# A change to a kernel

A Trainium2 kernel in Tile. Each change is traced through the code before it is run; then its result is given, and at the end why.

## The inputs

From the reference program:

~~~python
kernel_name = 'mk_prb_d1_jaxref_r4_b4dbb0'
~~~

The reference program's inputs, by name, type and shape:

~~~text
L0_attn_x: float32 [2, 1024, 512]
L0_attn_Wq: float32 [512, 512]
L0_attn_bq: float32 [512]
L0_attn_Wk: float32 [128, 512]
L0_attn_bk: float32 [128]
L0_attn_Wv: float32 [128, 512]
L0_attn_bv: float32 [128]
L0_attn_Wo: float32 [512, 512]
L0_attn_bo: float32 [512]
L0_attn_qn_w: float32 [32]
L0_attn_kn_w: float32 [32]
L0_attn_scale: float32 []
L0_ffn_W_gate: float32 [16, 512]
L0_ffn_W_qkv: float32 [1536, 512]
~~~

## The kernel

This version passes the check below. Parts that the changes do not touch are left out, as marked.

~~~python
import math
from contextlib import ExitStack
import concourse.bass as bass
import concourse.tile as tile
from concourse import mybir
from concourse._compat import with_exitstack
from concourse.masks import make_identity
F32 = mybir.dt.float32
F32R = mybir.dt.float32r
I32 = mybir.dt.int32
AF = mybir.ActivationFunctionType
ALU = mybir.AluOpType
AX = mybir.AxisListType
PSUM = bass.MemoryType.PSUM
DRAM = bass.MemoryType.DRAM
B, S, D = 2, 1024, 512
H, KV, HD = 16, 4, 32
NA = 784
WIN = 64
NBLK = B * S // 128
LN_EPS = 1e-5
RMS_EPS = 1e-8
MASK_FILL = -10000.0
INV_SQRT_HD = 1.0 / math.sqrt(HD)
SCORE_LIMIT = 60.0
VALUE_LIMIT = 1e6
ORDER = [1, 3, 0, 2]
class Fused:
    def __init__(self, ctx, tc, a):
        self.ctx, self.tc, self.nc, self.a = ctx, tc, tc.nc, a
    def constants(self):
        nc, tc, a = self.nc, self.tc, self.a
        k = self.k = self.ctx.enter_context(tc.tile_pool(name="keep", bufs=1))
        self.dr = self.ctx.enter_context(tc.tile_pool(name="dram", bufs=1, space=DRAM))
        self.ident = k.tile([128, 128], F32, name="ident")
        make_identity(nc, self.ident)
        self.ones = k.tile([128, 128], F32, name="ones")
        nc.gpsimd.memset(self.ones, 1.0)
        self.ecol = k.tile([128, 4, 8, 4], F32, name="ecol")
        nc.gpsimd.memset(self.ecol, 0.0)
        for c in range(4):
            nc.gpsimd.memset(self.ecol[:, c, :, c : c + 1], 1.0)
        self.sel = k.tile([128, 4, 128], F32R, name="sel")
        with tc.tile_pool(name="tmp", bufs=1) as tmp:
            selz = tmp.tile([128, 4, 128], F32, name="selz")
            nc.gpsimd.memset(selz, 0.0)
            nc.gpsimd.affine_select(
                selz.rearrange("p c (t j) -> p c t j", t=4),
                selz.rearrange("p c (t j) -> p c t j", t=4),
                pattern=[[-1, 4], [-32, 4], [0, 32]],
                compare_op=ALU.not_equal,
                fill=1.0,
                base=0,
                channel_multiplier=1,
            )
            nc.gpsimd.tensor_copy(self.sel, selz)
        self.hrev = k.tile([128, 16], F32, name="hrev")
        for h in range(H):
            nc.gpsimd.memset(self.hrev[:, h : h + 1], float(H - h))
        self.kf = k.tile([96, B * S], F32R, name="kf")
        self.kvf = k.tile([128, NBLK, 2, HD], F32, name="kvf")
        self.va = k.tile([128, NBLK, KV * HD], F32, name="va")
        self.vs = k.tile([128, NBLK, KV * HD], F32, name="vs")
        self.qs0 = k.tile([96, 4, 512], F32R, name="qs0")
        self.early, self.nstack = {}, 0
        self.bo = k.tile([128, D], F32, name="bo")
        self.flag = k.tile([1, 1], I32, name="flag")
        self.qa = [self.dr.tile([(H + KV) * HD, B * S], F32, name=f"qa_{s}") for s in "hl"]
        self.qf = [self.dr.tile([H * HD, B * S], F32, name=f"qf_{s}") for s in "hl"]
    def split(self, h, l, x, eng):
        self.nc.scalar.copy(h, x)
        eng.tensor_tensor(l, x, h.bitcast(F32), ALU.subtract)
    def newton_rsqrt(self, pool, out, v, shape, name):
        nc = self.nc
        t = pool.tile(shape, F32, name=f"{name}_t")
        y = pool.tile(shape, F32, name=f"{name}_y")
        nc.scalar.activation(t, v, AF.Ln)
        nc.scalar.activation(y, t, AF.Exp, scale=-0.5)
        nc.vector.scalar_tensor_tensor(t, v, -0.5, y, ALU.mult, ALU.mult)
        nc.vector.tensor_tensor(t, t, y, ALU.mult)
        nc.vector.scalar_tensor_tensor(out, t, 1.5, y, ALU.add, ALU.mult)
    def projections(self):
        nc, tc, a = self.nc, self.tc, self.a
        nc.scalar.preload_act_table_set("natural_log_exp_and_others")
        with ExitStack() as c:
            w = c.enter_context(tc.tile_pool(name="wts", bufs=1))
            self.p = c.enter_context(tc.tile_pool(name="work", bufs=2))
            self.ps = c.enter_context(tc.tile_pool(name="ps", bufs=3, space=PSUM))
            self.pt = c.enter_context(tc.tile_pool(name="pt", bufs=2, space=PSUM))
# ... lines 90 to 98 left out
            for g in range(4):
# ... lines 100 to 110 left out
                for t in range(4):
                    self.ffn_kv(g, t, (0,) if last else (0, 1))
                    self.norm_qk(g, t)
                if g == 0:
# ... lines 115 to 127 left out
                self.transposes_qk(g, 4)
            self.early[ORDER[0], 0] = self.ffn_stack(ORDER[0], 0)
            for t in range(4):
                self.ffn_kv(3, t, (1,))
    def weights(self, pool, stage, name, n, eng, tag="sel"):
        h = pool.tile([128, 4, n], F32R, bufs=1, name=f"{name}_h")
        l = pool.tile([128, 4, n], F32R, bufs=1, name=f"{name}_l")
        for kc in range(4):
            raw = stage.tile([128, n], F32, tag=tag, bufs=5 if tag == "pf" else 2, name=f"{name}_r{kc}")
            self.nc.sync.dma_start(raw, self.a[name][kc * 128 : (kc + 1) * 128, :])
            self.split(h[:, kc, :], l[:, kc, :], raw, eng)
        return h, l
    def small_tables(self, w):
        nc, a = self.nc, self.a
        self.ba = w.tile([128, 768], F32, name="ba")
        nc.scalar.dma_start(self.ba, a["ba"].partition_broadcast(128))
        nc.scalar.dma_start(self.bo, a["bo"].partition_broadcast(128))
        qk = w.tile([128, 65], F32, name="qkw")
        nc.scalar.dma_start(qk, a["qks"].partition_broadcast(128))
        cs = w.tile([128, 2, 8, HD], F32, name="cs")
        nc.scalar.dma_start(cs, a["cs"])
        wv = w.tile([128, 2, 2, HD], F32, name="wv")
        nc.gpsimd.tensor_copy(wv[:, 0, 0, :], qk[:, 0:32])
        nc.gpsimd.tensor_scalar(wv[:, 1, 0, :], qk[:, 32:64], qk[:, 64:65], None, ALU.mult)
        for i in range(2):
            for e in range(2):
                nc.gpsimd.tensor_copy(wv[:, i, 1, e::2], wv[:, i, 0, 1 - e :: 2])
        self.rt = w.tile([128, 2, 2, 8, HD], F32, name="rt")
        for i in range(2):
            for j in range(2):
                nc.gpsimd.tensor_tensor(
                    self.rt[:, i, j],
                    cs[:, j],
# ... lines 161 to 163 left out
        pr = w.tile([128, 2, HD], F32, name="prw")
        nc.vector.tensor_tensor(pr, wv[:, :, 0, :], wv[:, :, 0, :], ALU.mult)
        nc.vector.tensor_tensor(pr, pr[:, :, :], pr[:, :, :], ALU.max)
        pm = w.tile([128, 2, HD // 2], F32, name="pmw")
        nc.vector.tensor_tensor(pm, pr[:, :, 0::2], pr[:, :, 1::2], ALU.max)
        pp = w.tile([128, HD // 2], F32, name="ppw")
        nc.vector.tensor_tensor(pp, pm[:, 0, :], pm[:, 1, :], ALU.mult)
        self.bnd = w.tile([128, 8], F32, name="bnd")
# ... lines 172 to 175 left out
        self.kmax = w.tile([128, NBLK], F32, name="kmax")
    def load_x(self, g):
        nc, a = self.nc, self.a
        self.xg[g] = []
        for t in range(4 * g, 4 * g + 4):
            xg = self.p.tile([128, D], F32, tag="xg", bufs=4, name=f"xg{t}")
            nc.sync.dma_start(xg, a["x"][t * 128 : (t + 1) * 128, :])
            self.xg[g].append(xg)
    def ln(self, g, batches=((0, 1, 2, 3),)):
        nc, p = self.nc, self.p
        xg = self.xg[g]
        for ts in batches:
            n = len(ts)
            st = p.tile([128, 4, 6], F32, name="bst")
            mv = p.tile([128, 4, 2], F32, name="mv")
            var = p.tile([128, 4], F32, name="var")
            rs = p.tile([128, 4], F32, name="rs")
# ... lines 193 to 201 left out
    def transposes_x(self, g):
        nc = self.nc
        xh = self.p.tile([128, 4, 512], F32R, tag="xh", name=f"xh{g}")
        xl = self.p.tile([128, 4, 512], F32R, tag="xl", name=f"xl{g}")
        for t in range(4):
            ps = self.pt.tile([128, 4, 128], F32, tag="tr", name=f"xt{g}_{t}")
# ... lines 208 to 214 left out
        self.xt[g] = (xh, xl)
    def product(self, out, terms):
        n = len(terms)
        for i, (lhs, rhs) in enumerate(terms):
            self.nc.tensor.matmul(out, lhsT=lhs, rhs=rhs, start=i == 0, stop=i == n - 1)
    def token_terms(self, g, t, wts, lo, n):
        xh, xl = self.xt[g]
        wh, wl = wts
        sl = slice(t * 128, (t + 1) * 128)
        r = []
        for kc in range(4):
            r += [
                (xh[:, kc, sl], wh[:, kc, lo : lo + n]),
                (xh[:, kc, sl], wl[:, kc, lo : lo + n]),
                (xl[:, kc, sl], wh[:, kc, lo : lo + n]),
            ]
        return r
    def qkv(self, g, t):
        nc, p = self.nc, self.p
        if t == 0:
            self.gl = p.tile([128, 4, H], F32, tag="gl", name=f"gl{g}")
            self.ss = p.tile([128, 4, 20], F32, tag="ss", name=f"ss{g}")
            self.qk = {}
        ps = self.ps.tile([128, 1024], F32, tag="pj", name=f"qkv{g}_{t}")
        self.product(ps[:, 0:512], self.token_terms(g, t, self.wa, 0, 512))
        self.product(ps[:, 512:NA], self.token_terms(g, t, self.wa, 512, NA - 512))
        qk = p.tile([128, 20, HD], F32, tag="qk", bufs=4, name=f"qk{g}_{t}")
# ... lines 242 to 248 left out
        sq = p.tile([128, 20, HD], F32, tag="sq", bufs=1, name=f"sq{g}_{t}")
        nc.scalar.activation(sq, qk, AF.Square)
        nc.vector.tensor_reduce(self.ss[:, t, :], sq, AX.X, ALU.add)
    def shift_v(self, g):
        nc = self.nc
        b0 = 4 * g + (0 if g % 2 else 1)
        b1 = 4 * g + 4
        nc.scalar.dma_start(self.vs[0:64, b0:b1], self.va[64:128, b0 - 1 : b1 - 1])
        nc.scalar.dma_start(self.vs[64:128, b0:b1], self.va[0:64, b0:b1])
    def rope(self, g, t):
# ... lines 259 to 261 left out
        ta = p.tile([128, 20, HD], F32, tag="ta", bufs=1, name=f"ta{g}_{t}")
        tb = p.tile([128, 20, HD], F32, tag="tb", bufs=1, name=f"tb{g}_{t}")
        for i, lo, n in ((0, 0, H), (1, H, KV)):
            hs = slice(lo, lo + n)
            def tab(j, sl):
                v = self.rt[:, i, j, pos, sl]
                return v.unsqueeze(1).broadcast_to([128, n, v.shape[-1]])
# ... lines 269 to 274 left out
    def rms(self, g):
        nc, p = self.nc, self.p
        v = p.tile([128, 4, 20], F32, name="rmv")
        self.rr = p.tile([128, 4, 20], F32, tag="rr", name=f"rr{g}")
        nc.vector.tensor_scalar(v, self.ss, 1.0 / HD, RMS_EPS, ALU.mult, ALU.add)
        self.newton_rsqrt(p, self.rr, v, [128, 4, 20], "rm")
    def norm_qk(self, g, t):
        qk = self.qk[t]
        self.nc.vector.tensor_tensor(
            qk, qk, self.rr[:, t, :].unsqueeze(2).broadcast_to([128, 20, HD]), ALU.mult
        )
    def gate(self, g):
        nc, p = self.nc, self.p
        sh = [128, 4, H]
        def bc(v):
            return v.unsqueeze(2).broadcast_to(sh)
        m = p.tile([128, 4], F32, name="gm")
        s = p.tile([128, 4], F32, name="gs")
        e = p.tile(sh, F32, name="ge")
        q = p.tile(sh, F32, name="gq")
        self.oh = p.tile([128, 4, 2, H], F32, tag="oh", name=f"oh{g}")
# ... lines 296 to 307 left out
    def ffn_kv(self, g, t, parts=(0, 1)):
        nc, p = self.nc, self.p
        i0, n = parts[0], len(parts)
        ps = self.ps.tile([128, 1024], F32, tag="pj", name=f"fkv{g}_{t}_{i0}")
        for j, i in enumerate(parts):
            self.product(ps[:, j * 512 : (j + 1) * 512], self.token_terms(g, t, self.wkv, i * 512, 512))
        tmp = p.tile([128, 2, H, HD], F32, tag="sel", bufs=2, name=f"ftmp{g}_{t}_{i0}")
# ... lines 315 to 323 left out
    def k_stack(self, g):
        nc, p = self.nc, self.p
        ks = p.tile([128, 4, 3, HD], F32, tag="ks", bufs=1, name=f"ks{g}")
# ... lines 327 to 330 left out
        sq = p.tile([128, 4, HD], F32, name="ksq")
        nc.vector.tensor_tensor(sq, src, src, ALU.mult)
        nc.vector.tensor_reduce(self.kmax[:, 4 * g : 4 * g + 4], sq, AX.X, ALU.add)
        ps = self.pt.tile([128, 512], F32, tag="tr", name=f"kst{g}")
# ... lines 335 to 339 left out
    def ffn_q(self, g, hc):
# ... lines 341 to 343 left out
        ps = self.ps.tile([128, 2, 512], F32, tag="pj", name=f"fq{g}_{hc}")
# ... lines 345 to 355 left out
    def stage_out(self, ps, dst, hc, n, g):
        nc = self.nc
        for i in range(n):
            h = self.p.tile([128, 512], F32R, tag="soh", name=f"soh{g}_{hc}_{i}")
            l = self.p.tile([128, 512], F32R, tag="sol", name=f"sol{g}_{hc}_{i}")
            self.split(h, l, ps[:, i, :], nc.vector)
            r, t = slice((hc + i) * 128, (hc + i + 1) * 128), slice(g * 512, (g + 1) * 512)
            nc.sync.dma_start(dst[0][r, t], h.bitcast(F32))
            nc.sync.dma_start(dst[1][r, t], l.bitcast(F32))
    def transposes_qk(self, g, hc):
        nc = self.nc
        n = 2 if hc < 4 else 1
        ps = self.ps.tile([128, 2, 512], F32, tag="pj", name=f"tqk{g}_{hc}")
        for i in range(n):
            for t in range(4):
                nc.tensor.transpose(
                    ps[:, i, t * 128 : (t + 1) * 128],
                    self.qk[t].rearrange("p h d -> p (h d)")[:, (hc + i) * 128 : (hc + i + 1) * 128],
                    self.ident,
                )
        self.stage_out(ps[:, :n, :], self.qa, hc, n, g)
    def q_bound(self):
        nc, p = self.nc, self.p
        wh, wl = self.wq
        acc = p.tile([128, 4, H], F32, name="qb")
        for kc in range(4):
            t = p.tile([128, H, HD], F32, tag="sq", bufs=1, name=f"qbt{kc}")
# ... lines 383 to 386 left out
        ps = self.pt.tile([128, 512], F32, tag="tr", name="qbp")
        for kc in range(4):
# ... lines 389 to 393 left out
    def v_bound(self):
        nc, b = self.nc, self.bnd
        t = self.p.tile([128, 4], F32, name="vb")
        for i, (lo, src) in enumerate(((640, self.wa), (512, self.wkv))):
            w = src[0][:, :, lo : lo + (512 if i else 128)].bitcast(F32)
            nc.vector.tensor_reduce(t[:, 0:1], w, AX.XY, ALU.max)
            nc.vector.tensor_reduce(t[:, 1:2], w, AX.XY, ALU.min)
            nc.vector.tensor_scalar(t[:, 1:2], t[:, 1:2], -1.0, None, ALU.mult)
            nc.vector.tensor_tensor(t[:, 0:1], t[:, 0:1], t[:, 1:2], ALU.max)
            nc.vector.tensor_scalar(b[:, 3 + i : 4 + i], t[:, 0:1], D / VALUE_LIMIT, None, ALU.mult)
        bv = self.ba[:, 640:768]
        nc.vector.tensor_reduce(t[:, 0:1], bv, AX.X, ALU.max)
        nc.vector.tensor_reduce(t[:, 1:2], bv, AX.X, ALU.min)
        nc.vector.tensor_scalar(t[:, 1:2], t[:, 1:2], -1.0, None, ALU.mult)
        nc.vector.tensor_tensor(t[:, 0:1], t[:, 0:1], t[:, 1:2], ALU.max)
        nc.vector.scalar_tensor_tensor(b[:, 3:4], t[:, 0:1], 1.0 / VALUE_LIMIT, b[:, 3:4], ALU.mult, ALU.add)
    def decide(self):
        nc, p = self.nc, self.p
# ... lines 412 to 415 left out
        r = p.tile([128, 1], F32, name="bmax")
        nc.vector.tensor_reduce(r, b[:, 0:5], AX.X, ALU.max)
        ps = self.pt.tile([128, 512], F32, tag="tr", name="bmp")
        nc.tensor.transpose(ps[:1, :128], r, self.ident)
        m = p.tile([1, 1], F32, name="bmm")
        nc.vector.tensor_reduce(m, ps[:1, :128], AX.X, ALU.max)
        nc.vector.tensor_scalar(self.flag, m, 0.98, None, ALU.is_le)
    def fast(self):
        nc, tc, a = self.nc, self.tc, self.a
        with ExitStack() as c:
            self.f = c.enter_context(tc.tile_pool(name="f", reuse_waits="tile", bufs=2))
            self.fsc = c.enter_context(tc.tile_pool(name="fsc", reuse_waits="tile", bufs=3, space=PSUM))
            self.fnu = c.enter_context(tc.tile_pool(name="fnu", reuse_waits="tile", bufs=2, space=PSUM))
            self.fmi = c.enter_context(tc.tile_pool(name="fmi", reuse_waits="tile", bufs=1, space=PSUM))
            self.wo_h, self.wo_l = self.weights(self.f, self.f, "wo", D, nc.gpsimd, "pf")
            self.res, self.ys = {}, {}
            order = ORDER
            attn = [u for s in order for u in self.attn_units(s)]
            ffn = [u for s in order for u in self.ffn_units(s)]
            na, nf = len(attn), len(ffn)
            mix = []
            ia = 0
            for i, u in enumerate(ffn):
                mix.append(u)
                want = min(na, int((i + 1) * na / (0.8 * nf)))
                while ia < want:
                    mix.append(attn[ia])
                    ia += 1
            self.delayed = {}
            self.now = 0
            LAG = 2
            for i, u in enumerate(mix):
                self.now = i
                u[0]()
                for fn in self.delayed.pop(i, []):
                    fn()
                self.later(LAG, u[1])
            while self.delayed:
                self.now = min(self.delayed)
                for fn in self.delayed.pop(self.now):
                    fn()
    def later(self, n, fn):
        self.delayed.setdefault(self.now + n, []).append(fn)
    def load_stack(self, dst, src, rows, cols, order):
        for i, s in enumerate(order):
            self.nc.sync.dma_start(
                dst[i * 32 : (i + 1) * 32].bitcast(F32),
                src[s][rows, cols].rearrange("(h d) t -> d h t", d=HD),
            )
    def attn_units(self, s):
        return [self.attn_unit(s, *divmod(s, 2), c, u) for c in range(KV) for u in range(2)]
    def attn_unit(self, s, b, half, c, u):
        nc, f = self.nc, self.f
        box = {}
        head = half == 0 and u == 0
        def front():
            qs, ka = self.attn_stacks(s, c, u)
            pa = f.tile([128, 4, 4, 64], F32, tag="pa", bufs=3, name=f"pa{s}_{c}_{u}")
            for n in range(4):
                if n % 2 == 0:
                    sc = self.fsc.tile([128, 2, 256], F32, tag="sc", name=f"sa{s}_{c}_{u}_{n}")
                q0 = (4 * u + n) * 64
                k0 = max(0, q0 - (0 if half else 64))
                nc.tensor.matmul(
                    sc[:, n % 2, :].rearrange("p (h q) -> p h q", h=4),
                    lhsT=ka[:, 0, k0 : k0 + 128],
                    rhs=qs[:, :, n * 64 : n * 64 + 64],
                    start=True,
                    stop=True,
                )
                if n % 2:
                    nc.scalar.activation(
                        pa[:, n - 1 : n + 1].rearrange("p n h q -> p (n h q)"),
                        sc.rearrange("p n k -> p (n k)"),
                        AF.Exp,
                    )
            lo = 1 if head else 0
            m = pa[:, lo:].rearrange("p n h q -> p (n h) q")
            for sign, base in ((1, 64), (-1, 0)):
                nc.gpsimd.affine_select(
                    m, m, pattern=[[0, 16 - 4 * lo], [sign, 64]], compare_op=ALU.is_ge,
                    fill=0.0, base=base, channel_multiplier=-sign,
                )
            if head:
                nc.gpsimd.affine_select(
                    pa[:, 0], pa[:, 0], pattern=[[0, 4], [1, 64]], compare_op=ALU.is_ge,
                    fill=0.0, base=0, channel_multiplier=-1,
                )
            box["pa"] = pa
        def back():
            pa = box["pa"]
            if u == 0:
                self.numa = self.fnu.tile([128, 512], F32, tag="nu", name=f"na{s}_{c}")
                if c == 0:
                    self.dena = self.fmi.tile([128, 512], F32, tag="den", name=f"da{s}")
            for n in range(4):
                q0 = (4 * u + n) * 64
                blk = b * 8 + half * 4 + q0 // 128
                v = self.va if n % 2 or q0 + half == 0 else self.vs
                for t in range(4):
                    nc.tensor.matmul(
                        self.numa[32 * t : 32 * t + 32, q0 : q0 + 64],
                        lhsT=v[:, blk, c * 32 : c * 32 + 32],
                        rhs=pa[:, n, t, :],
                        start=True,
                        stop=True,
                        skip_group_check=True,
                    )
            for t in range(4):
                nc.tensor.matmul(
                    self.dena[32 * t : 32 * t + 32, u * 256 : u * 256 + 256].rearrange(
                        "p (n q) -> p n q", n=4
                    ),
                    lhsT=self.ecol[:, c].rearrange("p a b -> p (a b)"),
                    rhs=pa[:, :, t, :],
                    start=c == 0 and u == 0,
                    stop=c == KV - 1 and u == 1,
                    skip_group_check=True,
                )
            if u == 1:
                nt = f.tile([128, 512], F32, tag="nta", bufs=4, name=f"nta{s}_{c}")
                nc.scalar.copy(nt, self.numa)
                if c == 0:
                    self.nta = []
                self.nta.append(nt)
                if c == KV - 1:
                    self.attn_end(s, self.dena, self.nta)
        return front, back
    def attn_stacks(self, s, c, u):
        f = self.f
        qs = f.tile([96, 4, 256], F32R, tag="qsa", bufs=3, name=f"qsa{s}_{c}_{u}")
        q0 = s * 512 + u * 256
        self.load_stack(qs, self.qa, slice(c * 128, (c + 1) * 128), slice(q0, q0 + 256), (0, 0, 1))
        if u == 0:
            k0, k1 = s * 512 - (64 if s % 2 else 0), s * 512 + 512
            ka = f.tile([96, 1, 576], F32R, tag="ka", name=f"ka{s}_{c}")
            self.load_stack(
                ka[:, :, : k1 - k0], self.qa, slice((H + c) * HD, (H + c + 1) * HD), slice(k0, k1), (0, 1, 0)
            )
            self.ka = ka
        return qs, self.ka
    def ffn_stack(self, s, c):
        if (s, c) in self.early:
            return self.early.pop((s, c))
        self.nstack += 1
        if self.nstack % 2:
            qs = self.qs0
        else:
            qs = self.f.tile([96, 4, 512], F32R, tag="qsf", bufs=1, name=f"qsf{s}_{c}")
        self.load_stack(
            qs, self.qf, slice(c * 128, (c + 1) * 128), slice(s * 512, (s + 1) * 512), (0, 0, 1)
        )
        return qs
    def attn_end(self, s, den, nta):
        nc, f = self.nc, self.f
        rec = f.tile([128, 512], F32, tag="pf", bufs=5, name=f"rec{s}")
        rh = f.tile([128, 512], F32R, tag="rh", bufs=1, name=f"rh{s}")
        rl = f.tile([128, 512], F32R, tag="rl", bufs=1, name=f"rl{s}")
        nc.vector.reciprocal(rec, den)
        self.split(rh, rl, rec, nc.vector)
        ath = f.tile([128, 4, 512], F32R, tag="ath", bufs=1, name=f"ath{s}")
        atl = f.tile([128, 4, 512], F32R, tag="atl", bufs=1, name=f"atl{s}")
        def scale(c):
            bc = self.fmi.tile([128, 512], F32, tag="mi", bufs=2, name=f"bc{s}_{c}")
            nc.tensor.matmul(bc, lhsT=self.sel[:, c, :], rhs=rh, start=True, stop=False)
            nc.tensor.matmul(bc, lhsT=self.sel[:, c, :], rhs=rl, start=False, stop=True)
            nc.vector.tensor_tensor(nta[c], nta[c], bc, ALU.mult)
            self.split(ath[:, c, :], atl[:, c, :], nta[c], nc.vector)
        def oproj(t):
            po = self.fmi.tile([128, 512], F32, tag="mi", bufs=2, name=f"po{s}_{t}")
            sl = slice(t * 128, (t + 1) * 128)
            terms = []
            for c in range(4):
                terms += [
                    (ath[:, c, sl], self.wo_h[:, c, :]),
                    (ath[:, c, sl], self.wo_l[:, c, :]),
                    (atl[:, c, sl], self.wo_h[:, c, :]),
                ]
            self.product(po, terms)
            r = f.tile([128, D], F32, tag="res", bufs=6, name=f"res{s}_{t}")
            row = (s * 4 + t) * 128
            nc.sync.dma_start(r, self.a["x"][row : row + 128, :])
            nc.gpsimd.tensor_tensor(r, r, self.bo, ALU.add)
            nc.vector.tensor_tensor(r, r, po, ALU.add)
            self.res[s * 4 + t] = r
            self.finish(s * 4 + t)
        for c in range(4):
            self.later(1 + c, lambda c=c: scale(c))
        for t in range(4):
            self.later(8 + 2 * t, lambda t=t: oproj(t))
    def ffn_units(self, s):
        b, qc = divmod(s, 2)
        return [
            self.ffn_unit(s, b, qc, c, kb, kb == 0, kb == 4 * qc + 3)
            for c in range(4)
            for kb in range(4 * qc + 4)
        ]
    def ffn_unit(self, s, b, qc, c, kb, first, last):
        nc, f = self.nc, self.f
        blk = b * 8 + kb
        q0 = max(0, kb - 4 * qc) * 128
        n = 512 - q0
        box = {}
        def front():
            if first:
                self.qsf = self.ffn_stack(s, c)
                pf = f.tile([128, 4, 512], F32, tag="acc", bufs=5, name=f"acc{s}_{c}")
                pf = [pf[:, 0:2], pf[:, 2:4]]
            else:
                pf = [
                    f.tile([128, 2, 512], F32, tag="pf", bufs=5, name=f"pf{s}_{c}_{kb}_{i}") for i in range(2)
                ]
            qs = self.qsf
            for i in range(2):
                for j in range(2):
                    sc = self.fsc.tile([128, 512], F32, tag="sc", name=f"sf{s}_{c}_{kb}_{i}_{j}")
                    nc.tensor.matmul(
                        sc[:, 0:n],
                        lhsT=self.kf[:, blk * 128 : blk * 128 + 128],
                        rhs=qs[:, 2 * i + j, q0:512],
                        start=True,
                        stop=True,
                    )
                    nc.scalar.activation(pf[i][:, j, q0:512], sc[:, 0:n], AF.Exp, scale=INV_SQRT_HD)
                if kb >= 4 * qc:
                    nc.gpsimd.affine_select(
                        pf[i][:, :, q0 : q0 + 128], pf[i][:, :, q0 : q0 + 128],
                        pattern=[[0, 2], [1, 128]],
                        compare_op=ALU.is_ge, fill=0.0, base=0, channel_multiplier=-1,
                    )
            box["p"] = pf
        def back():
            pf = box["p"]
            if first:
                self.numf = self.fnu.tile([128, 512], F32, tag="nu", name=f"nf{s}_{c}")
                self.acc = pf
            else:
                for i in range(2):
                    nc.vector.tensor_tensor(
                        self.acc[i][:, :, q0:512], self.acc[i][:, :, q0:512], pf[i][:, :, q0:512], ALU.add
                    )
            for t in range(4):
                nc.tensor.matmul(
                    self.numf[32 * t : 32 * t + 32, q0:512],
                    lhsT=self.kvf[:, blk, 1, :],
                    rhs=pf[t // 2][:, t % 2, q0:512],
                    start=first,
                    stop=last,
                    skip_group_check=True,
                )
            if last:
                nt = f.tile([128, 512], F32, tag="ntf", bufs=4, name=f"ntf{s}_{c}")
                nc.scalar.copy(nt, self.numf)
                if c == 0:
                    self.ntf = []
                self.ntf.append((nt, self.acc))
                if c == 3:
                    self.ffn_end(s, self.ntf)
        return front, back
    def ffn_end(self, s, ntf):
        nc, f = self.nc, self.f
        box = {}
        def den():
            dn = self.fmi.tile([128, 512], F32, tag="mi", bufs=2, name=f"df{s}")
            for c in range(4):
                for t in range(4):
                    nc.tensor.matmul(
                        dn[32 * t : 32 * t + 32, :],
                        lhsT=self.ecol[:, c].rearrange("p a b -> p (a b)"),
                        rhs=ntf[c][1][t // 2][:, t % 2, :],
                        start=c == 0,
                        stop=c == 3,
                        skip_group_check=True,
                    )
            ds = f.tile([128, 512], F32, tag="pf", bufs=5, name=f"dnf{s}")
            nc.scalar.copy(ds, dn)
            box["ds"] = ds
        def rec():
            dt = self.fmi.tile([128, 4, 128], F32, tag="mi", bufs=2, name=f"dt{s}")
            for t in range(4):
                nc.tensor.transpose(dt[:, t, :], box["ds"][:, t * 128 : (t + 1) * 128], self.ident)
            r = f.tile([128, 4, 4, 4], F32, tag="rdf", name=f"rdf{s}")
            for t in range(4):
                nc.vector.reciprocal(
                    r[:, t], dt[:, t, :].rearrange("p (t j) -> p j t", j=32)[:, 0:4, :]
                )
            box["r"] = r
        def outp(t):
            yp = self.fmi.tile([128, 512], F32, tag="mi", bufs=2, name=f"yp{s}_{t}")
            for c in range(4):
                nc.tensor.transpose(
                    yp[:, c * 128 : (c + 1) * 128], ntf[c][0][:, t * 128 : (t + 1) * 128], self.ident
                )
            y = f.tile([128, H, HD], F32, tag="y", bufs=2, name=f"y{s}_{t}")
            nc.vector.tensor_tensor(
                y, yp.rearrange("p (h d) -> p h d", d=HD),
                box["r"][:, t].rearrange("p c t -> p (c t)").unsqueeze(2).broadcast_to([128, H, HD]),
                ALU.mult,
            )
            self.ys[s * 4 + t] = y
            self.finish(s * 4 + t)
        self.later(1, den)
        self.later(2, rec)
        for t in range(4):
            self.later(3 + t // 2, lambda t=t: outp(t))
    def finish(self, blk):
        if blk in self.ys and blk in self.res:
            nc = self.nc
            y, r = self.ys.pop(blk), self.res.pop(blk)
            yf = y.rearrange("p h d -> p (h d)")
            nc.vector.tensor_tensor(yf, yf, r, ALU.add)
            nc.sync.dma_start(self.a["out"][blk * 128 : (blk + 1) * 128, :], yf)
    def general(self):
        nc, tc, a = self.nc, self.tc, self.a
        N = B * S
        with ExitStack() as c:
            dr = c.enter_context(tc.tile_pool(name="gdram", bufs=1, space=DRAM))
            wp = c.enter_context(tc.tile_pool(name="gw", bufs=1))
            g = self.g = c.enter_context(tc.tile_pool(name="g", bufs=2))
            self.gps = c.enter_context(tc.tile_pool(name="gps", bufs=2, space=PSUM))
            self.gpo = c.enter_context(tc.tile_pool(name="gpo", bufs=2, space=PSUM))
            wo_h, wo_l = self.weights(wp, g, "wo", D, nc.vector)
            v_d = dr.tile([N, KV * HD], F32, name="v_d")
            nc.sync.dma_start(v_d.rearrange("(n p) d -> p n d", p=128), self.va)
            kv_d = dr.tile([N, 2, HD], F32, name="kv_d")
            nc.sync.dma_start(kv_d.rearrange("(n p) i d -> p n i d", p=128), self.kvf)
            kf_d = dr.tile([96, N], F32, name="kf_d")
            nc.sync.dma_start(kf_d, self.kf.bitcast(F32))
            o_d = [dr.tile([N, D], F32, name=f"o_d{i}") for i in range(2)]
            for kind in range(2):
                q_d = (self.qa, self.qf)[kind]
                with tc.For_i(0, B, 1) as b, tc.For_i(0, KV, 1) as cc:
                    qs = g.tile([96, 4, S], F32R, tag="gq", bufs=1, name=f"gq{kind}")
                    ks = g.tile([96, S], F32R, tag="gk", name=f"gk{kind}")
                    vs = g.tile([128, 8, HD], F32, tag="gv", name=f"gv{kind}")
                    cols = bass.ds(b * S, S)
                    self.load_stack(qs, q_d, bass.ds(cc * 128, 128), cols, (0, 0, 1))
                    if kind == 0:
                        for i, j in enumerate((0, 1, 0)):
                            nc.sync.dma_start(
                                ks[i * 32 : (i + 1) * 32].bitcast(F32),
                                self.qa[j][bass.ds(cc * HD + H * HD, HD), cols],
                            )
                        nc.sync.dma_start(
# ... lines 760 to 767 left out
                    for qb in range(8):
                        o = g.tile([128, 128], F32, tag="go", name=f"go{kind}_{qb}")
# ... lines 770 to 774 left out
            with tc.For_i(0, NBLK, 1) as n:
                rows = bass.ds(n * 128, 128)
                ao = g.tile([128, D], F32, tag="gao", name="gao")
                fo = g.tile([128, D], F32, tag="gfo", name="gfo")
                x = g.tile([128, D], F32, tag="gx", name="gx")
# ... lines 780 to 782 left out
                ps = self.gps.tile([128, 4, 128], F32, tag="gt", name="gat")
                for c4 in range(4):
                    nc.tensor.transpose(ps[:, c4, :], ao[:, c4 * 128 : (c4 + 1) * 128], self.ident)
                ah = g.tile([128, 4, 128], F32R, tag="gah", name="gah")
                al = g.tile([128, 4, 128], F32R, tag="gal", name="gal")
                self.split(ah, al, ps, nc.vector)
                po = self.gpo.tile([128, 512], F32, tag="gpo", name="gpo")
# ... lines 790 to 801 left out
    def general_head(self, kind, qb, t, qs, ks, vs, o):
        nc, g = self.nc, self.g
        sc = self.gps.tile([128, 2, 512], F32, tag="gsc", bufs=1, name=f"gsc{kind}_{qb}_{t}")
# ... lines 805 to 812 left out
        e = g.tile([128, S], F32, tag="ge", name=f"ge{kind}_{qb}_{t}")
# ... lines 814 to 825 left out
        m = g.tile([128, 1], F32, tag="gm", name=f"gm{kind}_{qb}_{t}")
# ... lines 827 to 831 left out
        et = g.tile([128, 8, 128], F32, tag="get", name=f"get{kind}_{qb}_{t}")
        for i in range(2):
            ps = self.gps.tile([128, 4, 128], F32, tag="gt", name=f"gt{kind}_{qb}_{t}_{i}")
# ... lines 835 to 838 left out
        pv = self.gpo.tile([128, 512], F32, tag="gpo", name=f"gpv{kind}_{qb}_{t}")
# ... lines 840 to 843 left out
def fused_kernel(ctx: ExitStack, tc: tile.TileContext, **a):
    m = Fused(ctx, tc, a)
    m.constants()
    m.projections()
    fits = tc.nc.values_load(m.flag[0:1, 0:1], min_val=0, max_val=1)
    with tc.If(fits == 1) as cmp:
        m.fast()
    with cmp.Else():
        m.general()
# ... lines 853 to 873 left out
def kernel(**inputs):
# ... lines 875 to 879 left out
    aps = {
        k: nc.dram_tensor(f"in_{k}", v.shape, mybir.dt.from_np(v.dtype), kind="ExternalInput").ap()
        for k, v in arrays.items()
    }
    aps["out"] = nc.dram_tensor("out_y", (B * S, D), F32, kind="ExternalOutput").ap()
# ... lines 885 to 889 left out
~~~

## The check

Each version is built for the chip and then run in the instruction-level simulator with its race detector on. The run must end, and the outputs must be finite and agree with the reference within bounds. A version can fail by a data race, a semaphore race, a deadlock, NaN or inf, wrong values, a read of memory that it has not written, or a refusal by the build. The simulator fills memory that was never written with NaN and refuses most reads of bytes that still belong to an earlier tile. Tile gives a tile its slot at its first write; tiles of one tag take their slots in the order in which the code first writes them, while other ready work may be reordered; a deadlock over slots is found when the kernel is built.

## Change 1, to the kernel above

~~~diff
--- before.py
+++ after.py
@@ -25,6 +25,8 @@
 SCORE_LIMIT = 60.0
 VALUE_LIMIT = 1e6
 ORDER = [1, 3, 0, 2]
+LAG = 2
+PF = 5
 class Fused:
     def __init__(self, ctx, tc, a):
         self.ctx, self.tc, self.nc, self.a = ctx, tc, tc.nc, a
@@ -133,7 +135,7 @@
         h = pool.tile([128, 4, n], F32R, bufs=1, name=f"{name}_h")
         l = pool.tile([128, 4, n], F32R, bufs=1, name=f"{name}_l")
         for kc in range(4):
-            raw = stage.tile([128, n], F32, tag=tag, bufs=5 if tag == "pf" else 2, name=f"{name}_r{kc}")
+            raw = stage.tile([128, n], F32, tag=tag, bufs=PF if tag == "pf" else 2, name=f"{name}_r{kc}")
             self.nc.sync.dma_start(raw, self.a[name][kc * 128 : (kc + 1) * 128, :])
             self.split(h[:, kc, :], l[:, kc, :], raw, eng)
         return h, l
@@ -424,71 +426,95 @@
         nc, tc, a = self.nc, self.tc, self.a
         with ExitStack() as c:
             self.f = c.enter_context(tc.tile_pool(name="f", reuse_waits="tile", bufs=2))
-            self.fsc = c.enter_context(tc.tile_pool(name="fsc", reuse_waits="tile", bufs=3, space=PSUM))
+            self.fsc = c.enter_context(tc.tile_pool(name="fsc", reuse_waits="tile", bufs=2, space=PSUM))
             self.fnu = c.enter_context(tc.tile_pool(name="fnu", reuse_waits="tile", bufs=2, space=PSUM))
             self.fmi = c.enter_context(tc.tile_pool(name="fmi", reuse_waits="tile", bufs=1, space=PSUM))
             self.wo_h, self.wo_l = self.weights(self.f, self.f, "wo", D, nc.gpsimd, "pf")
             self.res, self.ys = {}, {}
-            order = ORDER
-            attn = [u for s in order for u in self.attn_units(s)]
-            ffn = [u for s in order for u in self.ffn_units(s)]
-            na, nf = len(attn), len(ffn)
-            mix = []
-            ia = 0
-            for i, u in enumerate(ffn):
-                mix.append(u)
-                want = min(na, int((i + 1) * na / (0.8 * nf)))
-                while ia < want:
-                    mix.append(attn[ia])
-                    ia += 1
-            self.delayed = {}
-            self.now = 0
-            LAG = 2
-            for i, u in enumerate(mix):
-                self.now = i
-                u[0]()
-                for fn in self.delayed.pop(i, []):
-                    fn()
-                self.later(LAG, u[1])
-            while self.delayed:
-                self.now = min(self.delayed)
-                for fn in self.delayed.pop(self.now):
-                    fn()
-    def later(self, n, fn):
-        self.delayed.setdefault(self.now + n, []).append(fn)
+            with tc.manual_schedule(engines={mybir.EngineType.PE}):
+                self.interleave()
+    def interleave(self):
+        main = [u for s in ORDER for u in self.ffn_units(s)]
+        fill = []
+        for n, s in enumerate(ORDER):
+            at = self.attn_items(s)
+            mi = self.proj_items(ORDER[n - 1]) if n else []
+            k = 4
+            fill += at[:k]
+            while k < len(at) or mi:
+                fill += mi[:1] + at[k : k + 1]
+                mi, k = mi[1:], k + 1
+        tail = self.proj_items(ORDER[-1])
+        total = sum(c for c, _ in fill)
+        work = sum(u[0] for u in main)
+        due = {}
+        self.due = lambda n, fn: due.setdefault(self.now + n, []).append(fn)
+        done = spent = 0.0
+        self.open = False
+        for i in range(len(main) + LAG):
+            self.now = i
+            if i < len(main):
+                main[i][1]()
+            if i >= LAG:
+                main[i - LAG][3]()
+            if i < len(main):
+                main[i][2]()
+                done += main[i][0]
+            for fn in due.pop(i, []):
+                while self.open:
+                    cost, go = fill.pop(0)
+                    go()
+                    spent += cost
+                fn()
+            while fill and (spent + 0.5 * fill[0][0]) * work <= done * total:
+                cost, fn = fill.pop(0)
+                fn()
+                spent += cost
+        for _, fn in fill:
+            fn()
+        while due or tail:
+            self.now += 1
+            for fn in due.pop(self.now, []):
+                fn()
+            for _, fn in tail[:2]:
+                fn()
+            tail = tail[2:]
     def load_stack(self, dst, src, rows, cols, order):
         for i, s in enumerate(order):
             self.nc.sync.dma_start(
                 dst[i * 32 : (i + 1) * 32].bitcast(F32),
                 src[s][rows, cols].rearrange("(h d) t -> d h t", d=HD),
             )
-    def attn_units(self, s):
-        return [self.attn_unit(s, *divmod(s, 2), c, u) for c in range(KV) for u in range(2)]
+    def attn_items(self, s):
+        units = [self.attn_unit(s, *divmod(s, 2), c, u) for c in range(KV) for u in range(2)]
+        items = []
+        for i in range(len(units) + 1):
+            if i < len(units):
+                items.append((430, units[i][0]))
+            if i:
+                items.append((1160, units[i - 1][1]))
+        return items
     def attn_unit(self, s, b, half, c, u):
         nc, f = self.nc, self.f
         box = {}
         head = half == 0 and u == 0
         def front():
             qs, ka = self.attn_stacks(s, c, u)
-            pa = f.tile([128, 4, 4, 64], F32, tag="pa", bufs=3, name=f"pa{s}_{c}_{u}")
+            sc = self.fsc.tile([128, 4, 256], F32, tag="sc", name=f"sa{s}_{c}_{u}")
             for n in range(4):
-                if n % 2 == 0:
-                    sc = self.fsc.tile([128, 2, 256], F32, tag="sc", name=f"sa{s}_{c}_{u}_{n}")
                 q0 = (4 * u + n) * 64
                 k0 = max(0, q0 - (0 if half else 64))
                 nc.tensor.matmul(
-                    sc[:, n % 2, :].rearrange("p (h q) -> p h q", h=4),
+                    sc[:, n, :].rearrange("p (h q) -> p h q", h=4),
                     lhsT=ka[:, 0, k0 : k0 + 128],
                     rhs=qs[:, :, n * 64 : n * 64 + 64],
                     start=True,
                     stop=True,
                 )
-                if n % 2:
-                    nc.scalar.activation(
-                        pa[:, n - 1 : n + 1].rearrange("p n h q -> p (n h q)"),
-                        sc.rearrange("p n k -> p (n k)"),
-                        AF.Exp,
-                    )
+            pa = f.tile([128, 4, 4, 64], F32, tag="pa", bufs=3, name=f"pa{s}_{c}_{u}")
+            nc.scalar.activation(
+                pa.rearrange("p n h q -> p (n h q)"), sc.rearrange("p n k -> p (n k)"), AF.Exp
+            )
             lo = 1 if head else 0
             m = pa[:, lo:].rearrange("p n h q -> p (n h) q")
             for sign, base in ((1, 64), (-1, 0)):
@@ -568,30 +594,39 @@
         return qs
     def attn_end(self, s, den, nta):
         nc, f = self.nc, self.f
-        rec = f.tile([128, 512], F32, tag="pf", bufs=5, name=f"rec{s}")
+        rec = f.tile([128, 512], F32, tag="pf", bufs=PF, name=f"rec{s}")
         rh = f.tile([128, 512], F32R, tag="rh", bufs=1, name=f"rh{s}")
         rl = f.tile([128, 512], F32R, tag="rl", bufs=1, name=f"rl{s}")
         nc.vector.reciprocal(rec, den)
         self.split(rh, rl, rec, nc.vector)
-        ath = f.tile([128, 4, 512], F32R, tag="ath", bufs=1, name=f"ath{s}")
-        atl = f.tile([128, 4, 512], F32R, tag="atl", bufs=1, name=f"atl{s}")
+        self.norm = nta, rh, rl
+    def proj_items(self, s):
+        nc, f = self.nc, self.f
+        box = {}
         def scale(c):
-            bc = self.fmi.tile([128, 512], F32, tag="mi", bufs=2, name=f"bc{s}_{c}")
+            nta, rh, rl = self.norm
+            if c == 0:
+                box["h"] = f.tile([128, 4, 512], F32R, tag="ath", bufs=1, name=f"ath{s}")
+                box["l"] = f.tile([128, 4, 512], F32R, tag="atl", bufs=1, name=f"atl{s}")
+            bc = self.fmi.tile([128, 512], F32, tag="mi", name=f"bc{s}_{c}")
             nc.tensor.matmul(bc, lhsT=self.sel[:, c, :], rhs=rh, start=True, stop=False)
             nc.tensor.matmul(bc, lhsT=self.sel[:, c, :], rhs=rl, start=False, stop=True)
             nc.vector.tensor_tensor(nta[c], nta[c], bc, ALU.mult)
-            self.split(ath[:, c, :], atl[:, c, :], nta[c], nc.vector)
-        def oproj(t):
-            po = self.fmi.tile([128, 512], F32, tag="mi", bufs=2, name=f"po{s}_{t}")
+            self.split(box["h"][:, c, :], box["l"][:, c, :], nta[c], nc.gpsimd)
+        def oproj(t, part):
+            if part == 0:
+                box["po"] = self.fmi.tile([128, 512], F32, tag="mi", name=f"po{s}_{t}")
+            po = box["po"]
             sl = slice(t * 128, (t + 1) * 128)
-            terms = []
-            for c in range(4):
-                terms += [
-                    (ath[:, c, sl], self.wo_h[:, c, :]),
-                    (ath[:, c, sl], self.wo_l[:, c, :]),
-                    (atl[:, c, sl], self.wo_h[:, c, :]),
-                ]
-            self.product(po, terms)
+            for c in (2 * part, 2 * part + 1):
+                h, l = box["h"][:, c, sl], box["l"][:, c, sl]
+                for i, (x, w) in enumerate(((h, self.wo_h), (h, self.wo_l), (l, self.wo_h))):
+                    nc.tensor.matmul(
+                        po, lhsT=x, rhs=w[:, c, :], start=c == 0 and i == 0, stop=c == 3 and i == 2
+                    )
+            self.open = part == 0
+            if part == 0:
+                return
             r = f.tile([128, D], F32, tag="res", bufs=6, name=f"res{s}_{t}")
             row = (s * 4 + t) * 128
             nc.sync.dma_start(r, self.a["x"][row : row + 128, :])
@@ -599,10 +634,8 @@
             nc.vector.tensor_tensor(r, r, po, ALU.add)
             self.res[s * 4 + t] = r
             self.finish(s * 4 + t)
-        for c in range(4):
-            self.later(1 + c, lambda c=c: scale(c))
-        for t in range(4):
-            self.later(8 + 2 * t, lambda t=t: oproj(t))
+        items = [(430, lambda c=c: scale(c)) for c in range(4)]
+        return items + [(1280, lambda t=t, p=p: oproj(t, p)) for t in range(4) for p in range(2)]
     def ffn_units(self, s):
         b, qc = divmod(s, 2)
         return [
@@ -616,34 +649,41 @@
         q0 = max(0, kb - 4 * qc) * 128
         n = 512 - q0
         box = {}
-        def front():
+        def front(i):
+            if i == 0:
+                begin()
+            score(i)
+        def begin():
             if first:
                 self.qsf = self.ffn_stack(s, c)
                 pf = f.tile([128, 4, 512], F32, tag="acc", bufs=5, name=f"acc{s}_{c}")
                 pf = [pf[:, 0:2], pf[:, 2:4]]
             else:
-                pf = [
-                    f.tile([128, 2, 512], F32, tag="pf", bufs=5, name=f"pf{s}_{c}_{kb}_{i}") for i in range(2)
-                ]
-            qs = self.qsf
-            for i in range(2):
+                pf = [None, None]
+            box["p"], box["q"] = pf, self.qsf
+        def score(i):
+            pf, qs = box["p"], box["q"]
+            if pf[i] is None:
+                pf[i] = f.tile([128, 2, 512], F32, tag="pf", bufs=PF, name=f"pf{s}_{c}_{kb}_{i}")
+            if True:
+                sc = self.fsc.tile([128, 2, 512], F32, tag="sc", name=f"sf{s}_{c}_{kb}_{i}")
                 for j in range(2):
-                    sc = self.fsc.tile([128, 512], F32, tag="sc", name=f"sf{s}_{c}_{kb}_{i}_{j}")
                     nc.tensor.matmul(
-                        sc[:, 0:n],
+                        sc[:, j, 0:n],
                         lhsT=self.kf[:, blk * 128 : blk * 128 + 128],
                         rhs=qs[:, 2 * i + j, q0:512],
                         start=True,
                         stop=True,
                     )
-                    nc.scalar.activation(pf[i][:, j, q0:512], sc[:, 0:n], AF.Exp, scale=INV_SQRT_HD)
+                nc.scalar.activation(
+                    pf[i][:, :, q0:512], sc[:, :, 0:n], AF.Exp, scale=INV_SQRT_HD
+                )
                 if kb >= 4 * qc:
                     nc.gpsimd.affine_select(
                         pf[i][:, :, q0 : q0 + 128], pf[i][:, :, q0 : q0 + 128],
                         pattern=[[0, 2], [1, 128]],
                         compare_op=ALU.is_ge, fill=0.0, base=0, channel_multiplier=-1,
                     )
-            box["p"] = pf
         def back():
             pf = box["p"]
             if first:
@@ -671,12 +711,12 @@
                 self.ntf.append((nt, self.acc))
                 if c == 3:
                     self.ffn_end(s, self.ntf)
-        return front, back
+        return 4 * 2 * 1.75 * n / 4 + 100, lambda: front(0), lambda: front(1), back
     def ffn_end(self, s, ntf):
         nc, f = self.nc, self.f
         box = {}
         def den():
-            dn = self.fmi.tile([128, 512], F32, tag="mi", bufs=2, name=f"df{s}")
+            dn = self.fmi.tile([128, 512], F32, tag="mi", name=f"df{s}")
             for c in range(4):
                 for t in range(4):
                     nc.tensor.matmul(
@@ -687,11 +727,11 @@
                         stop=c == 3,
                         skip_group_check=True,
                     )
-            ds = f.tile([128, 512], F32, tag="pf", bufs=5, name=f"dnf{s}")
+            ds = f.tile([128, 512], F32, tag="pf", bufs=PF, name=f"dnf{s}")
             nc.scalar.copy(ds, dn)
             box["ds"] = ds
         def rec():
-            dt = self.fmi.tile([128, 4, 128], F32, tag="mi", bufs=2, name=f"dt{s}")
+            dt = self.fmi.tile([128, 4, 128], F32, tag="mi", name=f"dt{s}")
             for t in range(4):
                 nc.tensor.transpose(dt[:, t, :], box["ds"][:, t * 128 : (t + 1) * 128], self.ident)
             r = f.tile([128, 4, 4, 4], F32, tag="rdf", name=f"rdf{s}")
@@ -701,7 +741,7 @@
                 )
             box["r"] = r
         def outp(t):
-            yp = self.fmi.tile([128, 512], F32, tag="mi", bufs=2, name=f"yp{s}_{t}")
+            yp = self.fmi.tile([128, 512], F32, tag="mi", name=f"yp{s}_{t}")
             for c in range(4):
                 nc.tensor.transpose(
                     yp[:, c * 128 : (c + 1) * 128], ntf[c][0][:, t * 128 : (t + 1) * 128], self.ident
@@ -714,16 +754,16 @@
             )
             self.ys[s * 4 + t] = y
             self.finish(s * 4 + t)
-        self.later(1, den)
-        self.later(2, rec)
+        self.due(1, den)
+        self.due(2, rec)
         for t in range(4):
-            self.later(3 + t // 2, lambda t=t: outp(t))
+            self.due(3 + t, lambda t=t: outp(t))
     def finish(self, blk):
         if blk in self.ys and blk in self.res:
             nc = self.nc
             y, r = self.ys.pop(blk), self.res.pop(blk)
             yf = y.rearrange("p h d -> p (h d)")
-            nc.vector.tensor_tensor(yf, yf, r, ALU.add)
+            nc.gpsimd.tensor_tensor(yf, yf, r, ALU.add)
             nc.sync.dma_start(self.a["out"][blk * 128 : (blk + 1) * 128, :], yf)
     def general(self):
         nc, tc, a = self.nc, self.tc, self.a
~~~

### Trace

1. The diff in order.
 - Constants `LAG = 2`, `PF = 5`; `weights` reads `PF` for tag `pf`.
 - `fast`: `fsc` goes from 3 to 2 bufs; the emission loop moves under `tc.manual_schedule(engines={mybir.EngineType.PE})`.
 - `interleave`: new pacing of `main` (FFN units) against `fill` (attention and projection items), with `due` callbacks and `self.open`.
 - `attn_items`, `attn_unit.front`: one `[128,4,256]` `sc` tile, one Exp.
 - `attn_end`/`proj_items`: scale and output projection become items; `mi` drops to 1 buffer; `po` is filled in two parts; a subtract goes to gpsimd.
 - `ffn_unit`: front in two halves, `sc` `[128,2,512]`.
 - `ffn_end`: `due(3 + t)` replaces `later(3 + t // 2)`; `finish` adds on gpsimd.

2. PSUM space. `sc` is 1024 fp32 = 4 KiB = 2 banks, times 2 bufs = 4. `nu` 2, `den` 1, `mi` 1. The sum is 8 banks of 8, so it fits. Each matmul writes 256 columns (n=0,1 in the first bank, n=2,3 in the second) or up to 512 columns of one bank; the one-bank rule of the Trainium skill's PSUM page holds.

3. New gpsimd operands. `split(..., nta[c], nc.gpsimd)` reads `nta[c]` and `box["h"]` in SBUF and writes SBUF; `finish` adds `yf` and `r`, both SBUF. GpSimd cannot touch PSUM, and neither operand is there. Legal.

4. `self.norm`: could a later `attn_end` overwrite it before `scale` reads it? `attn_items` gives f0, f1, b0, f2, b1, f3, b2, f4, b3 … b7, 16 items. Fill per phase is f0, f1, b0, f2, then mi0, b1, mi1, f3, mi2, b2, mi3, f4, mi4, b3 … mi11, b7. The next `attn_end` is in b7, after all 12 projection items. Closed. `nta` (4 bufs): b1 takes the first new one, after scale(0) read the old. Closed.

5. `mi` with one buffer: does `den`, `dt` or `yp` fall between the two halves of `po`? Before each due callback in the main loop `while self.open:` drains fill until part 1 has run, and the item between the halves is an attention item without `mi`; in the final loop `tail[:2]` emits both halves together. Closed.

6. `pf` with 5 slots: at front(0) of unit i, units i-1 and i-2 hold 4, plus one. With `ds` live a sixth is asked for; the Exp waits, but PE goes on to back(i-2), which does not depend on that Exp and releases two. That place closes.

7. `acc` with 5: four of the old stream plus c=0 of the new; `den` is due at i+1, the next acc at i+3 or later. Closed.

8. `ntf` with 4 bufs. Suspicion: is a new `nt` asked for before `outp` has read the old four, now that PE order is fixed? Let L be the last unit of a stream. Its `ffn_end` runs in iteration i = L+2. `self.due(3 + t, ...)` puts outp(0..3) in iterations i+3 … i+6. Each outp transposes all four `ntf[c][0]`, so no slot is released before outp(3) in i+6.
 The next stream has 8 units per c where qc=1 and 4 where qc=0. `ORDER` is 1, 3, 0, 2. From 1 to 3 the c=0 `nt` copy comes in iteration i+8: after outp(3). From 3 to 0 the c=0 units are L+1 … L+4, and the back of L+4 is in iteration i+4: two iterations before outp(3). So `nc.scalar.copy(nt, self.numf)` for stream 0, c=0 waits for transposes that stand later in the PE order. The copy itself is on ACT, so PE blocks only if it needs something this copy frees: the `nu` slot.

9. `nu` has 2 bufs, shared by `numf` and `numa`. Numbers: s=1 is units 0–31, s=3 is 32–63, so L=63, i=65. Back of unit 67 (s=0, c=0 last) in iteration 69; back of unit 68 (c=1 first) in 70, which first writes a new `numf`; outp(2) in 70; outp(3) in 71. From 69 to 71, slot X is held by `nf0_0`, uncopied. In 70 `nf0_1` takes slot Y if no `numa` holds it, and keeps it until its c=1 back in iteration 73. Any `numa` live or opened before outp(3) is one too many.

10. Pacing. Unit cost is 3.5n+100: 1892, 1444, 996, 548 for n=512, 384, 256, 128. A c of qc=1 has n summing to 3328: 12448; of qc=0, 4880. `work` = 2·4·12448 + 2·4·4880 = 138624. Attention per stream: 8·430+8·1160 = 12720. Projection: 4·430+8·1280 = 11960, three times in fill. `total` = 50880+35880 = 86760. Ratio 0.625866.
 Phases end at spent 12720, 37400, 62080, 86760. Last phase from 62080: f0 62510, f1 62940, b0 64100, f2 64530, mi0 64960, b1 66120, mi1 66550, f3 66980, mi2 67410, then b2 (1160).
 Iteration 69: done = 99584+4880+1892+1444 = 107800, limit 67468. mi2 needs 66980+215 = 67195: emitted. b2 needs 67410+580 = 67990: not emitted. Here b1 has run, so `numa` of c=0 has its copy and its slot comes free.
 Iteration 70: back of unit 68 takes slot Y for `nf0_1`. done = 108796, limit 68091. b2: 67990 ≤ 68091, emitted after outp(2). b2 is unit c=1, u=0: `self.numa = self.fnu.tile(...)`, first written by a PE matmul.
 Could a forced drain have shifted this? A drain adds to `spent` as well, and this phase has no `po` before mi4, so the position at 70 stands.

11. The cycle. b2's `numa` matmul on PE waits for a `nu` slot. Slot X waits for the copy of `nf0_0`, which waits for an `ntf` slot, which waits for outp(3)'s transposes of stream 3, emitted in iteration 71 behind b2 on PE. Slot Y waits for the last c=1 back, in iteration 73, also behind b2. With PE held to code order, nothing can move. Before the change, PE carried no `manual_schedule`, so a ready transpose could go ahead.

12. `y` (2) and `res` (6): projections of stream 3 finish by spent 62080, before iteration 68, so those `y` tiles are released. No second fault there. The code of `general` and `projections` is partly left out and not needed.

13. Weighing: addresses, banks, values and operand legality close. One fault remains, fixed by arithmetic: the slot cycle among `ntf`, `nu` and PE order around iteration 70, found when the kernel is built. The margin is 102 cost units, computed exactly from printed lines. Forecast: the build reports a deadlock.

Verdict before the run: it deadlocks (chance of passing: 6 in 100).

### Result

The version deadlocked.

~~~text
DeadlockException: Deadlock detected!
Tile qsf0_3_5161 (needed by I-5162, InstDMACopy from kernel.py::484) is waiting for a slot of tag 'qsf' of pool 'f' (bufs=1); all of that tag's slots are held by qsf0_1_4853.
Tile ntf0_0_4923 (needed by I-4924, InstTensorCopy from kernel.py::708) is waiting for a slot of tag 'ntf' of pool 'f' (bufs=4); all of that tag's slots are held by ntf3_0_3963, ntf3_1_4233, ntf3_2_4471, ntf3_3_4733.
Tile qsa2_3_1_5589 (needed by I-5590, InstDMACopy from kernel.py::484) is waiting for a slot of tag 'qsa' of pool 'f' (bufs=3); all of that tag's slots are held by qsa2_2_0_5059, qsa2_2_1_5212, qsa2_3_0_5402.
Tile na2_1_4985 (needed by I-4986, InstMatmult from kernel.py::542) is waiting for a slot of tag 'nu' of pool 'fnu' (bufs=2); all of that tag's slots are held by nf0_0_4787, nf0_1_4965.
Tile res2_1_5916 (needed by I-5917, InstDMACopy from kernel.py::632) is waiting for a slot of tag 'res' of pool 'f' (bufs=6); all of that tag's slots are held by res0_0_5188, res0_1_5351, res0_2_5505, res0_3_5732, res2_0_5890, res3_3_4584.
If the tiles on a line above must be live at the same time, raise bufs= for their tag or give some of them another tag.
  line 925, in kernel: with tile.TileContext(nc, schedule_with_timeline_sim=True) as tc:
~~~

## Trying a fix

Steps 8 to 11 found this fault: `ntf0_0` waits on `ntf3_0` to `ntf3_3`, and `na2_1` waits on `nf0_0` and `nf0_1`. A repair must emit outp(3) by `ffn_end`'s iteration plus 4, yet keep the last stream's spacing, because `y` has 2 slots and its projections come in the tail.

~~~diff
--- before.py
+++ after.py
@@ -758,5 +758,5 @@
         self.due(2, rec)
         for t in range(4):
-            self.due(3 + t, lambda t=t: outp(t))
+            self.due(3 + (t if s == ORDER[-1] else t // 2), lambda t=t: outp(t))
     def finish(self, blk):
         if blk in self.ys and blk in self.res:
~~~

outp(3) of stream 3 moves to iteration 69, ahead of b2 in 70; stream 0's moves to 85, where the forced drain emits only b5 and mi9, neither opening a `numa`. Pairing risks `y`, but streams 1 and 3 are projected before their outputs and stream 0 has three blocks ready. Stream 2 keeps one output per projection. No memory is added. What remains is a deadlock or race that the first one hid. Chance of passing: 86 in 100.

The patched version passed the check.

The run confirms that the build finds no slot cycle and that the outputs agree; the patched version was not run on a chip. The patch cures the fault by moving outp(1) and outp(2) one iteration earlier and outp(3) two for the first three streams. The bound in the text before the patch, `ffn_end`'s iteration plus 4, is stricter than this cycle needs: the callbacks of an iteration are emitted before its paced fill, so outp(3) of stream 3 in iteration 70, plus 5, would also stand ahead of b2. It gives up that part of the spreading and adds no wait. The last stream's branch was not tested alone. Another place to mend is the `ntf` slot count, if SBUF has room.

## Why change 1 failed

The deciding rule is that a tile whose tag has all its slots held waits until the last reader or writer of one of the tiles holding them has run. When that reader stands on a pinned engine behind an instruction that needs the waiting tile's progress, nothing can move. That a tile takes its slot at its first write comes from the check's text, and the order from the code. Before the change the outputs came in pairs, the last pair no later than the iteration of the next stream's first `nt` copy, and PE was not under `manual_schedule`.

On a chip. The build stops while the instructions are being ordered, so no program exists and nothing reaches a chip.

The trace in hindsight. Steps 8 to 11 decided it, and they hold. The message settles the doubt in step 10 whether drains could shift the position. Step 11 took from the name `manual_schedule` that PE keeps code order; the printed lines do not define it, and the result agrees. The patched version passed with the same pinning, the same slot counts and only the outputs' iterations changed, which bears the steps out.

To carry over. When an engine is pinned to code order and callbacks are spread over later iterations, check for every stream boundary, the shortest stream first, that the last reader of a full tag is emitted before any instruction on that engine whose slot depends on the tag's next tile.
